# A change to a kernel

A Trainium2 kernel in Tile. Each change is traced through the code before it is run; then its result is given, and at the end why.

## The inputs

The reference program's inputs, by name, type and shape:

~~~text
x: float32 [32, 64, 256]
cond_1024: float32 [32, 256]
L0_cond_W: float32 [256, 512]
L0_cond_b: float32 [256]
L0_cond_alpha: float32 [256]
L0_ffn_W_A: float32 [8, 64, 256]
L0_ffn_W_B: float32 [8, 512, 64]
L0_ffn_W_up: float32 [8, 512, 256]
L0_ffn_W_down: float32 [8, 256, 512]
L1_cond_Wx: float32 [256, 256]
L1_cond_Wh: float32 [256, 256]
L1_cond_b: float32 [256]
L1_ffn_w1: float32 [1024, 256]
L1_ffn_w2: float32 [256, 1024]
~~~

## The kernel

This version passes the check below. Parts that the changes do not touch are left out, as marked.

~~~python
from contextlib import ExitStack
import concourse.bass as bass
import concourse.tile as tile
from concourse import mybir
from concourse._compat import with_exitstack
from concourse.masks import make_identity
F32 = mybir.dt.float32
BF = mybir.dt.bfloat16
I32 = mybir.dt.int32
U32 = mybir.dt.uint32
AF = mybir.ActivationFunctionType
ALU = mybir.AluOpType
AX = mybir.AxisListType
PSUM = bass.MemoryType.PSUM
DRAM = bass.MemoryType.DRAM
SP = mybir.EngineType.SP
P = 128
B, T, D = 32, 64, 256
KC = D // P
TB = 256
NB = B * T // TB
NS = TB // B
TT = TB // P
# ... lines 24 to 42 stand in the diff
HID = 1024
HC = HID // P
EPS = 1e-5
MAGIC = 1.5 * 2.0**23
@with_exitstack
def two_layer_kernel(
    ctx: ExitStack,
    tc: tile.TileContext,
    x_tok: bass.AP,
    x_t: bass.AP,
# ... lines 53 to 66 left out
):
    nc = tc.nc
    const = ctx.enter_context(tc.tile_pool(name="const", bufs=1))
    keep = ctx.enter_context(tc.tile_pool(name="keep", bufs=1))
    blk = ctx.enter_context(tc.tile_pool(name="blk", bufs=3))
    work = ctx.enter_context(tc.tile_pool(name="work", bufs=3))
    small = ctx.enter_context(tc.tile_pool(name="small", bufs=4))
    wts_p = ctx.enter_context(tc.tile_pool(name="wts_p", bufs=WB))
    dram = ctx.enter_context(tc.tile_pool(name="dram", bufs=1, space=DRAM))
    ps_s = ctx.enter_context(tc.tile_pool(name="ps_s", bufs=2, space=PSUM))
    ps_g = ctx.enter_context(tc.tile_pool(name="ps_g", bufs=1, space=PSUM))
    ps_u = ctx.enter_context(tc.tile_pool(name="ps_u", bufs=1, space=PSUM))
    ps_m = ctx.enter_context(tc.tile_pool(name="ps_m", bufs=3, space=PSUM))
    def load(ap, tag, eng=None):
        t = const.tile(list(ap.shape), F32, tag=tag, name=tag)
        (eng or nc.sync).dma_start(out=t, in_=ap)
        return t
    def load_bias(ap, tag):
# ... lines 85 to 113 stand in the diff
    nc.gpsimd.affine_select(
        out=before_f, in_=ones[:, 0:P], pattern=[[1, P]], compare_op=ALU.is_gt,
        fill=0.0, base=0, channel_multiplier=-1,
    )
    before = const.tile([P, P], BF, tag="before", name="before")
    nc.vector.tensor_copy(before, before_f)
    half = const.tile([P, TT, 2], F32, tag="half", name="half")
# ... lines 121 to 157 stand in the diff
        for i in range(3):
            rows = slice(32 * i, 32 * (i + 1))
            nc.vector.tensor_copy(part, t)
            nc.vector.tensor_copy(out3[rows, :], part[rows, :])
# ... lines 162 to 169 stand in the diff
    nc.gpsimd.memset(magic, MAGIC)
    leak1 = const.tile([P, KC], F32, tag="leak1", name="leak1")
# ... lines 172 to 184 stand in the diff
            nc.sync.dma_start(
                out=w_ab[par::2, h * R : (h + 1) * R, 0:WBC].rearrange("q r f -> r q f"),
                in_=w_b[par * R : (par + 1) * R, :, h * WBC : (h + 1) * WBC],
            )
    for kc in range(KC):
        for h in range(2):
            c0 = WBC + kc * P + h * R
            nc.sync.dma_start(
# ... lines 193 to 204 stand in the diff
                nc.tensor.matmul(
# ... lines 206 to 212 stand in the diff
            for kc in range(KC):
                for j in range(G):
                    f = c * P + j * GW
                    nc.tensor.matmul(
                        pst[j * GW : (j + 1) * GW, c, s], w[:, kc, f : f + GW], hp[:, kc, :],
                        start=False, stop=(kc == KC - 1), skip_group_check=True,
                    )
# ... lines 220 to 226 stand in the diff
        s = slice(t * B, (t + 1) * B)
        if t:
            hp = hs[k][:, :, (t - 1) * B : t * B]
        else:
            hp = hs[k - 1][:, :, TB - B : TB] if k else condT
        v = small.tile([P, KC, B], F32, tag="v", name="v")
        nc.vector.tensor_tensor(v, hp, leak, ALU.mult)
        recur(ps1[k], wc, hp, t)
        g = small.tile([P, KC, B], F32, tag="g", name="g")
        nc.scalar.activation(g, ps1[k][:, :, s], AF.Sigmoid)
        gz = small.tile([P, KC, B], F32, tag="gz", name="gz")
        nc.vector.tensor_tensor(gz, g, xT[k][:, :, s], ALU.mult)
        pre = small.tile([P, KC, B], F32, tag="pre", name="pre")
        nc.vector.tensor_tensor(pre, gz, v, ALU.add)
        nc.scalar.activation(hs[k][:, :, s], pre, AF.Tanh)
# ... lines 242 to 275 stand in the diff
            bestf.unsqueeze(2).to_broadcast([P, TT * 2, E]), ALU.is_equal,
        )
# ... lines 278 to 292 stand in the diff
            for u in range(tt):
                nc.tensor.matmul(pr[:, tt, :], ones_b, both[:, u, :], start=False, stop=False)
            nc.tensor.matmul(pr[:, tt, :], before, both[:, tt, :], start=False, stop=True)
        for tt in range(TT):
            nc.vector.tensor_tensor(taken, taken, both[:, tt, :], ALU.add)
        row = small.tile([P, TT, E], F32, tag="row", name="row")
        nc.vector.tensor_tensor(row, pr, ebase.unsqueeze(1).to_broadcast([P, TT, E]), ALU.add)
        mine = small.tile([P, TT * 2, E], F32, tag="mine", name="mine")
        mine4 = mine.rearrange("p (t i) e -> p t i e", t=TT)
        for i in range(2):
            nc.vector.tensor_tensor(mine4[:, :, i, :], sel4[:, :, i, :], row, ALU.mult)
        slot = small.tile([P, TT * 2], I32, tag="slot", name="slot")
        slot_f = small.tile([P, TT * 2], F32, tag="slot_f", name="slot_f")
# ... lines 306 to 316 stand in the diff
            out=xg_rows[:, :],
            out_offset=bass.IndirectOffsetOnAxis(ap=slot, axis=0),
            in_=rows, in_offset=None, bounds_check=E * REG - 1, oob_is_err=True,
        )
        for _, other in scatters + [(k, z) for z in spare]:
            tc.declare_no_dep(s.ins, other.ins, reason="rows of their own")
        for k0, other in fetches:
# ... lines 324 to 330 stand in the diff
            return
# ... lines 332 to 388 stand in the diff
    wab, wue, wde, xg, xgT, ghT, aT, ys = {}, {}, {}, {}, {}, {}, {}, {}
# ... lines 390 to 400 stand in the diff
        f = nc.sync.dma_start(out=xg[i], in_=xg_rows[bass.ds(r_i, P), :])
        for k0, other in scatters:
            if k0 > k:
                tc.declare_no_dep(f.ins, other.ins, reason="a tile that was full before")
        if k < NB - 1:
            for other in behind + spare:
                tc.declare_no_dep(f.ins, other.ins, reason="a tile that was full before")
        fetches.append((k, f))
        wab[i] = wts_p.tile([P, WBC + WAC], F32, tag="wab", name=f"wab{i}")
        nc.sync.dma_start(out=wab[i], in_=w_ab[bass.ds(e_i, 1)].rearrange("o p c -> (o p) c"))
        wue[i] = wts_p.tile([P, KC, F], F32, tag="wue", name=f"wue{i}")
# ... lines 412 to 414 left out
    def t_turn(i):
        pt = ps_m.tile([P, KC, P], F32, tag="m", name="ptx")
# ... lines 417 to 420 left out
    def t_gh(i):
        pt = ps_m.tile([P, P], F32, tag="m", name="pgh")
        for kc in range(KC):
# ... lines 424 to 459 left out
    def t_down(i):
        y = ps_m.tile([P, D], F32, tag="m", name="y")
        for f in range(FC):
            nc.tensor.matmul(
                y, aT[i][:, f, :], wde[i][:, f, :],
                start=(f == 0), stop=(f == FC - 1),
            )
            if f == 1:
                yield
        ys[i] = work.tile([P, D], F32, tag="ys", name=f"ys{i}")
        nc.scalar.activation(ys[i], y, AF.Identity, scale=xg[i][:, D + 1 : D + 2])
# ... lines 471 to 477 stand in the diff
        stores.append(s)
    def tiles():
        loaded = 0
        for j in range(-2, NT + 1):
            while ready[0] < min(j + 3, NT):
                yield None
            while loaded < min(j + 1 + AHEAD, ready[0]):
                t_load(loaded)
                loaded += 1
            if 0 <= j < NT:
                t_g(j)
                yield 0.7
                for _ in t_up(j):
                    yield 0.9
                yield 0.9
# ... lines 493 to 498 stand in the diff
                for _ in t_down(j - 1):
                    yield 0.9
                yield 0.9
    acc, yk = {}, {}
    def fetch(k):
        acc[k] = wts_p.tile([P, TT, D], F32, tag="wab", name=f"acc{k}")
        nc.sync.dma_start(out=acc[k], in_=x_tok[:, k])
        yk[k] = wts_p.tile([P, 2, TT, D], F32, tag="wde", name=f"yk{k}")
        for i in range(2):
            r0 = i * B * T + k * TB
            nc.sync.dma_start(
                out=yk[k][:, i], in_=yd_rows[r0 : r0 + TB, :].rearrange("(t p) d -> p t d", p=P)
            )
    def combine(k):
        for i in range(2):
            nc.vector.tensor_tensor(acc[k], acc[k], yk[k][:, i], ALU.add)
    ps2 = {}
    xn, pre2 = {}, {}
    def x_turn(k):
        xn[k] = work.tile([P, KC, TB], F32, tag="xn", name="xn", bufs=2)
        pt = ps_m.tile([P, KC, TB], F32, tag="m", name="pt")
        for c in range(KC):
            for tt in range(TT):
                nc.tensor.transpose(
                    pt[:, c, tt * P : (tt + 1) * P], acc[k][:, tt, c * P : (c + 1) * P], ident
                )
        nc.scalar.activation(xn[k], pt, AF.Copy)
# ... lines 526 to 533 stand in the diff
        s = slice(t * B, (t + 1) * B)
        if t:
            hp = hs2[k][:, :, (t - 1) * B : t * B]
        else:
            hp = hs2[k - 1][:, :, TB - B : TB] if k else condT
        recur(ps2[k], wh, hp, t)
# ... lines 540 to 547 stand in the diff
        pm = ps_m.tile([P, 1], F32, tag="m", name="pm")
        nc.tensor.matmul(pm, ones[:, 0:P], part, start=True, stop=True)
        s = const.tile([P, 1], F32, tag=f"s_{name}", name=f"s_{name}")
        nc.vector.tensor_scalar(s, pm, 1.0 / (P * n1 * n2), EPS, ALU.mult, ALU.max)
        inv = small.tile([P, 1], F32, tag="inv", name="inv")
        nc.vector.reciprocal(inv, s)
        q = const.tile([P, n1, n2], BF, tag=f"q_{name}", name=f"q_{name}")
        wq[name] = q if name == "w1" else q.rearrange("p k (a d) -> p (k a) d", d=D)
        ws_[name] = s
        yield
        nc.vector.tensor_scalar(src, src, inv, 1.0, ALU.mult, ALU.min)
        yield
        nc.vector.tensor_scalar(src, src, -1.0, MAGIC, ALU.max, ALU.add)
        yield
        nc.vector.tensor_scalar(q, src, -MAGIC, None, ALU.add)
        yield
    def scales(am, s_w, tag):
        n = am.shape[1]
        nc.vector.tensor_scalar(am, am, EPS, None, ALU.max)
        sc = small.tile([P, n], F32, tag=f"qs{tag}", name="qs")
        nc.vector.reciprocal(sc, am)
        nc.vector.tensor_scalar(sc, sc, 127.0, None, ALU.mult)
        dq = small.tile([P, n], F32, tag=f"dq{tag}", name="dq")
        nc.vector.tensor_scalar(dq, am, 1.0 / 127.0, s_w, ALU.mult, ALU.mult)
        return sc, dq
    def integers(r, src, sc, tag):
        n = src.shape[-1]
        nc.scalar.activation(r, src, AF.Identity, bias=magic, scale=sc)
# ... lines 576 to 640 stand in the diff
                pass
    def pull(g, cost):
        while cost > 0:
            c = next(g, None)
            if c is None:
# ... lines 646 to 714 stand in the diff
    xs = i["x"].transpose(1, 0, 2).reshape(B * T, D)
    return {
        "x_tok": xs.reshape(NB, TT, P, D).transpose(2, 0, 1, 3),
        "x_t": xs.reshape(NB, TB, KC, P).transpose(3, 0, 2, 1),
        "cond_t": split(i["cond_1024"].T, KC),
        "w_c": split(i["L0_cond_W"].T, 2 * KC),
        "b_c": i["L0_cond_b"].reshape(1, D),
        "alpha": i["L0_cond_alpha"].reshape(KC, P).T,
        "w_a": split(i["L0_ffn_W_A"].reshape(E * R, D).T, KC),
# ... lines 724 to 732 left out
def kernel(**inputs):
# ... lines 734 to 739 left out
    for name, a in _layouts({k: _np.asarray(v) for k, v in inputs.items()}).items():
        a = _np.ascontiguousarray(a)
        arrays[f"in_{name}_dram"] = a
        args.append(nc.dram_tensor(f"in_{name}_dram", a.shape, F32, kind="ExternalInput").ap())
    args.append(nc.dram_tensor("out_dram", (B * T, D), F32, kind="ExternalOutput").ap())
# ... lines 745 to 749 left out
~~~

## The check

Each version is built for the chip and then run in the instruction-level simulator with its race detector on. The run must end, and the outputs must be finite and agree with the reference within bounds. A version can fail by a data race, a semaphore race, a deadlock, NaN or inf, wrong values, a read of memory that it has not written, or a refusal by the build. The simulator fills memory that was never written with NaN and refuses most reads of bytes that still belong to an earlier tile. Tile gives a tile its slot at its first write; tiles of one tag take their slots in the order in which the code first writes them, while other ready work may be reordered; a deadlock over slots is found when the kernel is built. The race detector takes semaphore waits and drains, with what follows from them, as order. Queue order serves between TensorE's matmuls and transposes, except in the row-tile case below; on another engine it does not order a compute instruction's write after an earlier compute instruction's read, whatever the distance. It also counts as data races, when nothing orders them, two engines on one PSUM bank and 32-partition quadrant, reads included; two matmuls from different row tiles of one tiling mode into one bank and quadrant; and two Pool instructions in which different Q7 cores both read or both write the same 16 partitions, the cores being counted from each operand's start partition. A wait on an engine's compute instruction covers its earlier compute instructions. Most reads of SBUF or PSUM bytes last written under another tensor's name are refused, padding included.

## Change 1, to the kernel above

~~~diff
--- before.py
+++ after.py
@@ -24,19 +24,20 @@
 E, R, F = 8, 64, 512
 FC = F // P
 NTT = NB * TT
-ZR = TB + P
-REG = B * T + P
+JT = B * T // P + 1
+REG = (JT + 1) * P
 NT = (2 * B * T - E) // P + E
 DONE = [max(0, 2 * TB // P * (k + 1) - E + 1) for k in range(NB - 1)] + [NT]
-NS_T = NT - 2 * B * T // P
-ROWS = E * REG + NS_T * P
+ROWS = E * REG
 RW = D + 2
-YROWS = 2 * B * T + (E + NS_T) * P
+YROWS = 2 * B * T
 G = 4
 GW = P // G
 WBC = F // 2
 WAC = KC * P
-STEP = 1.6
+STEP = 1.5
+LAG = 5
+WARM = 0.22
 AHEAD = 3
 WB = AHEAD + 2
 XB = AHEAD + 4
@@ -85,29 +86,28 @@
         t = const.tile([3 * 32, D], F32, tag=tag, name=tag)
         nc.vector.memset(t, 0.0)
         for i in range(3):
-            nc.gpsimd.dma_start(out=t[32 * i : 32 * i + 1, :], in_=ap)
+            nc.sync.dma_start(out=t[32 * i : 32 * i + 1, :], in_=ap)
         return t
     xT = {}
     def load_xT(k):
         xT[k] = blk.tile([P, KC, TB], F32, tag="xT", name=f"xT{k}")
         nc.sync.dma_start(out=xT[k], in_=x_t[:, k])
+    warm_in = const.tile([P, 512], BF, tag="warm_in", name="warm_in")
+    nc.vector.memset(warm_in, 0.0)
+    ones = const.tile([P, TB], F32, tag="ones", name="ones")
+    nc.vector.memset(ones, 1.0)
     wc = load(w_c, "wc")
     load_xT(0)
-    condT = load(cond_t, "condT", nc.gpsimd)
-    bc3 = load_bias(b_c, "bc")
-    al = load(alpha, "al", nc.gpsimd)
+    condT = load(cond_t, "condT", nc.scalar)
+    bc1 = load(b_c, "bc1", nc.scalar)
+    al = load(alpha, "al", nc.scalar)
     load_xT(1)
     wa = load(w_a, "wa")
-    wx = load(w_x, "wx")
-    wh = load(w_h, "wh")
-    bh3 = load_bias(b_h, "bh")
-    w1f = load(w1, "wf", nc.gpsimd)
+    bc3 = load_bias(b_c, "bc")
     ident = const.tile([P, P], F32, tag="ident", name="ident")
     make_identity(nc, ident)
     ident_b = const.tile([P, P], BF, tag="identb", name="ident_b")
     nc.vector.tensor_copy(ident_b, ident)
-    ones = const.tile([P, TB], F32, tag="ones", name="ones")
-    nc.gpsimd.memset(ones, 1.0)
     ones_b = const.tile([P, P], BF, tag="onesb", name="ones_b")
     nc.gpsimd.memset(ones_b, 1.0)
     before_f = const.tile([P, P], F32, tag="before_f", name="before_f")
@@ -121,37 +121,20 @@
     nc.gpsimd.memset(half, 0.5)
     eid = const.tile([P, E], F32, tag="eid", name="eid")
     ebase = const.tile([P, E], F32, tag="ebase", name="ebase")
-    tno = const.tile([1, NT], F32, tag="tno", name="tno")
-    tnoP = const.tile([1, NT], F32, tag="tnoP", name="tnoP")
-    given = keep.tile([1, E], F32, tag="given", name="given")
-    base = keep.tile([1, E + 1], F32, tag="base", name="base")
-    cum = keep.tile([1, E + 1], F32, tag="cum", name="cum")
+    jno = const.tile([P, JT, E], F32, tag="jno", name="jno")
+    pno = const.tile([P, 1], F32, tag="pno", name="pno")
+    left = keep.tile([P, JT, E], F32, tag="left", name="left")
     htok = keep.tile([P, NTT, 2, RW], F32, tag="htok", name="htok")
-    zrow = keep.tile([P, E, RW], F32, tag="zrow", name="zrow")
-    zsp = [wts_p.tile([P, RW], F32, tag="xg", name="zsp", bufs=XB) for _ in range(NS_T)]
-    def more_constants():
-        nc.gpsimd.iota(eid, [[1, E]], channel_multiplier=0, allow_small_or_imprecise_dtypes=True)
-        nc.gpsimd.iota(ebase, [[REG, E]], channel_multiplier=0, allow_small_or_imprecise_dtypes=True)
-        nc.gpsimd.iota(tno, [[1, NT]], channel_multiplier=0, allow_small_or_imprecise_dtypes=True)
-        nc.gpsimd.iota(tnoP, [[P, NT]], channel_multiplier=0, allow_small_or_imprecise_dtypes=True)
-        nc.gpsimd.memset(given, 0.0)
-        nc.gpsimd.iota(
-            base, [[REG, E + 1]], channel_multiplier=0, allow_small_or_imprecise_dtypes=True
-        )
-        nc.gpsimd.memset(cum, 0.0)
-        nc.gpsimd.iota(
-            htok[:, :, :, D].bitcast(I32), [[P, NTT], [B * T, 2]], channel_multiplier=1
-        )
-        nc.gpsimd.memset(zrow, 0.0)
-        nc.gpsimd.iota(
-            zrow[:, :, D].bitcast(I32), [[P, E]], base=2 * B * T, channel_multiplier=1
-        )
-        for i, z in enumerate(zsp):
-            nc.gpsimd.memset(z, 0.0)
-            nc.gpsimd.iota(
-                z[:, D : D + 1].bitcast(I32), [[0, 1]], base=2 * B * T + (E + i) * P,
-                channel_multiplier=1,
-            )
+    zrow = keep.tile([P, RW], F32, tag="zrow", name="zrow")
+    free = dict(allow_small_or_imprecise_dtypes=True)
+    nc.gpsimd.iota(eid, [[1, E]], channel_multiplier=0, **free)
+    nc.gpsimd.iota(ebase, [[REG, E]], channel_multiplier=0, **free)
+    nc.gpsimd.iota(htok[:, :, :, D].bitcast(I32), [[P, NTT], [B * T, 2]], channel_multiplier=1)
+    nc.gpsimd.iota(jno, [[1, JT], [0, E]], channel_multiplier=0, **free)
+    nc.gpsimd.iota(pno, [[0, 1]], channel_multiplier=1, **free)
+    nc.gpsimd.memset(left, 1.0)
+    nc.gpsimd.memset(zrow, 0.0)
+    nc.gpsimd.iota(zrow[:, D : D + 1].bitcast(I32), [[0, 1]], base=YROWS, channel_multiplier=0)
     def split3(t, tag):
         out3 = const.tile([3 * 32, D], BF, tag=f"{tag}3", name=f"{tag}3")
         part = small.tile([3 * 32, D], BF, tag="part3", name="part3", bufs=1)
@@ -162,8 +145,6 @@
             if i < 2:
                 nc.vector.tensor_tensor(t, t, part, ALU.subtract)
         return out3
-    bc3 = split3(bc3, "bc")
-    bh3 = split3(bh3, "bh")
     ones3 = const.tile([3 * 32, TB], BF, tag="ones3", name="ones3")
     nc.vector.memset(ones3, 1.0)
     magic = const.tile([P, 1], F32, tag="magic", name="magic")
@@ -172,13 +153,8 @@
     nc.vector.tensor_scalar(leak1, al, -1.0, 1.0, ALU.mult, ALU.add)
     leak = const.tile([P, KC, B], F32, tag="leak", name="leak")
     nc.vector.tensor_copy(leak, leak1.unsqueeze(2).to_broadcast([P, KC, B]))
-    more_constants()
     xg_rows = dram.tile([ROWS, RW], F32, tag="xg_rows", name="xg_rows")
     yd_rows = dram.tile([YROWS, D], F32, tag="yd_rows", name="yd_rows")
-    spare = [
-        nc.sync.dma_start(out=xg_rows[E * REG + i * P : E * REG + (i + 1) * P, :], in_=z)
-        for i, z in enumerate(zsp)
-    ]
     w_ab = dram.tile([E, P, WBC + WAC], F32, tag="w_ab", name="w_ab")
     for par in range(2):
         for h in range(2):
@@ -193,12 +169,23 @@
                 out=w_ab[:, :, c0 : c0 + R].rearrange("e p r -> p e r"),
                 in_=wa[:, kc, :].rearrange("p (e r) -> p e r", e=E),
             )
+    spare = [nc.sync.dma_start(out=xg_rows[JT * P : (JT + 1) * P, :], in_=zrow)]
+    wx = load(w_x, "wx")
+    wh = load(w_h, "wh")
+    bh3 = load_bias(b_h, "bh")
+    w1f = load(w1, "w1f")
+    w2f = load(w2.rearrange("p (k a) d -> p k (a d)", k=KC), "w2f")
+    def warm(us):
+        idle = ps_m.tile([P, 512], F32, tag="m", name="idle")
+        for _ in range(max(1, round(us / WARM))):
+            nc.tensor.matmul(idle, warm_in[:, 0:P], warm_in, start=True, stop=True)
     hs, hs2 = {}, {}
-    def prefill(pst, w, w0, bias3, src):
+    def prefill(pst, w, w0, bias, src):
+        lhs, rhs = bias
         for c in range(KC):
             cols = slice(c * P, (c + 1) * P)
             nc.tensor.matmul(
-                pst[:, c, :], bias3[:, cols], ones3,
+                pst[:, c, :], lhs[:, cols], rhs,
                 start=(c == 0), stop=False, skip_group_check=True,
             )
             for kc in range(KC):
@@ -206,7 +193,7 @@
                     pst[:, c, :], w[:, w0 + kc, cols], src[:, kc, :],
                     start=False, stop=(kc == KC - 1), skip_group_check=True,
                 )
-                yield 0.55
+                yield 0.4
     def recur(pst, w, hp, t):
         s = slice(t * B, (t + 1) * B)
         for c in range(KC):
@@ -220,7 +207,24 @@
     ps1 = {}
     def pre1(k):
         ps1[k] = ps_s.tile([P, KC, TB], F32, tag="s1", name=f"s1_{k}")
-        yield from prefill(ps1[k], wc, KC, bc3, xT[k])
+        yield from prefill(ps1[k], wc, KC, (bc3, ones3), xT[k])
+    def pre1_first():
+        ps1[0] = ps_s.tile([P, KC, TB], F32, tag="s1", name="s1_0")
+        for s in (slice(0, B), slice(B, TB)):
+            for c in range(KC):
+                cols = slice(c * P, (c + 1) * P)
+                nc.tensor.matmul(
+                    ps1[0][:, c, s], bc1[:, cols], ones[0:1, s],
+                    start=(c == 0 and s.start == 0), stop=False, skip_group_check=True,
+                )
+                for kc in range(KC):
+                    nc.tensor.matmul(
+                        ps1[0][:, c, s], wc[:, KC + kc, cols], xT[0][:, kc, s],
+                        start=False, stop=(kc == KC - 1), skip_group_check=True,
+                    )
+                    if s.start and kc:
+                        yield 0.8
+            yield 0.0
     def step1(k, t):
         if t == 0:
             hs[k] = blk.tile([P, KC, TB], F32, tag="hs", name=f"hs{k}")
@@ -242,34 +246,42 @@
     taken = keep.tile([P, E], BF, tag="taken", name="taken")
     nc.gpsimd.memset(taken, 0.0)
     scatters, fetches, zeros = [], [], []
-    def route(k):
-        sc = small.tile([P, TT, E], F32, tag="sc", name="sc")
-        for tt in range(TT):
-            cols = slice(tt * P, (tt + 1) * P)
-            pg = ps_m.tile([P, E * R], F32, tag="m", name="pg")
-            for kc in range(KC):
-                nc.tensor.matmul(
-                    pg, hs[k][:, kc, cols], wa[:, kc, :],
-                    start=(kc == 0), stop=(kc == KC - 1),
-                )
-                if kc == 0:
-                    yield 0.9
-            sq = work.tile([P, E, R], F32, tag="sq", name="sq", bufs=2)
-            nc.scalar.activation(sq, pg.rearrange("p (e r) -> p e r", e=E), AF.Square)
-            nc.vector.tensor_reduce(sc[:, tt, :], sq, AX.X, ALU.add)
-            yield 0.9
-        top = small.tile([P, TT, E], F32, tag="top", name="top")
-        best = small.tile([P, TT, E], U32, tag="best", name="best")
-        for tt in range(TT):
-            nc.vector.max(top[:, tt, :], sc[:, tt, :])
-            nc.vector.max_index(best[:, tt, :], top[:, tt, :], sc[:, tt, :])
+    sc, top, best = {}, {}, {}
+    def score(k, tt):
+        if tt == 0:
+            sc[k] = small.tile([P, TT, E], F32, tag="sc", name="sc")
+            top[k] = small.tile([P, TT, E], F32, tag="top", name="top")
+            best[k] = small.tile([P, TT, E], U32, tag="best", name="best")
+        cols = slice(tt * P, (tt + 1) * P)
+        pg = ps_m.tile([P, E * R], F32, tag="m", name="pg")
+        for kc in range(KC):
+            nc.tensor.matmul(
+                pg, hs[k][:, kc, cols], wa[:, kc, :],
+                start=(kc == 0), stop=(kc == KC - 1),
+            )
+            if kc == 0:
+                yield 0.86
+        sq = work.tile([P, E, R], F32, tag="sq", name="sq", bufs=2)
+        nc.scalar.activation(sq, pg.rearrange("p (e r) -> p e r", e=E), AF.Square)
+        nc.vector.tensor_reduce(sc[k][:, tt, :], sq, AX.X, ALU.add)
+        nc.vector.max(top[k][:, tt, :], sc[k][:, tt, :])
+        nc.vector.max_index(best[k][:, tt, :], top[k][:, tt, :], sc[k][:, tt, :])
+        yield 0.86
+        pt = ps_m.tile([P, D], F32, tag="m", name="pth")
+        for c in range(KC):
+            nc.tensor.transpose(pt[:, c * P : (c + 1) * P], hs[k][:, c, cols], ident)
+        nc.scalar.activation(
+            htok[:, k * TT + tt, :, 0:D], pt.unsqueeze(1).to_broadcast([P, 2, D]), AF.Copy
+        )
+        yield 0.35
+    def place(k):
         root = small.tile([P, TT, 2], F32, tag="root", name="root")
-        nc.gpsimd.tensor_tensor(root, top[:, :, 0:2], half, ALU.pow)
+        nc.gpsimd.tensor_tensor(root, top[k][:, :, 0:2], half, ALU.pow)
         dif = small.tile([P, TT, 2], F32, tag="dif", name="dif")
         for i in range(2):
             nc.gpsimd.tensor_tensor(dif[:, :, i], root[:, :, i], root[:, :, 1 - i], ALU.subtract)
         bestf = small.tile([P, TT * 2], F32, tag="bestf", name="bestf")
-        nc.vector.tensor_copy(bestf.rearrange("p (t i) -> p t i", t=TT), best[:, :, 0:2])
+        nc.vector.tensor_copy(bestf.rearrange("p (t i) -> p t i", t=TT), best[k][:, :, 0:2])
         sel = small.tile([P, TT * 2, E], F32, tag="sel", name="sel")
         nc.vector.tensor_tensor(
             sel, eid.unsqueeze(1).to_broadcast([P, TT * 2, E]),
@@ -278,15 +290,7 @@
         both = small.tile([P, TT, E], BF, tag="both", name="both")
         sel4 = sel.rearrange("p (t i) e -> p t i e", t=TT)
         nc.vector.tensor_tensor(both, sel4[:, :, 0, :], sel4[:, :, 1, :], ALU.add)
-        for tt in range(TT):
-            cols = slice(tt * P, (tt + 1) * P)
-            pt = ps_m.tile([P, D], F32, tag="m", name="pth")
-            for c in range(KC):
-                nc.tensor.transpose(pt[:, c * P : (c + 1) * P], hs[k][:, c, cols], ident)
-            nc.scalar.activation(
-                htok[:, k * TT + tt, :, 0:D], pt.unsqueeze(1).to_broadcast([P, 2, D]), AF.Copy
-            )
-            yield 0.8
+        yield 0.0
         pr = ps_m.tile([P, TT, E], F32, tag="m", name="prk")
         for tt in range(TT):
             nc.tensor.matmul(pr[:, tt, :], ones_b, taken, start=True, stop=False)
@@ -306,11 +310,12 @@
         nc.vector.tensor_reduce(slot_f, mine, AX.X, ALU.add)
         nc.vector.tensor_copy(slot, slot_f)
         nc.scalar.activation(htok[:, k * TT : (k + 1) * TT, :, D + 1], dif, AF.Sigmoid)
-        yield 0.8
         for tt in range(TT):
             for i in range(2):
                 j = tt * 2 + i
                 scatter(k, htok[:, k * TT + tt, i, :], slot[:, j : j + 1])
+        yield 0.3
+        make_table(k)
         yield 0.1
     def scatter(k, rows, slot):
         s = nc.gpsimd.indirect_dma_start(
@@ -324,7 +329,8 @@
             if k0 < k:
                 tc.declare_no_dep(s.ins, other.ins, reason="tiles that were full before")
         scatters.append((k, s))
-    tables, first, ready = {}, [], [0]
+    tables, first, ready, since, now = {}, [], [0], [], [0]
+    behind = []
     def make_table(k):
         m = DONE[k] - ready[0]
         if not m:
@@ -332,57 +338,48 @@
         pc = ps_m.tile([P, E], F32, tag="m", name="pc")
         nc.tensor.matmul(pc, ones_b, taken, start=True, stop=True)
         last = k == NB - 1
-        te = small.tile([1, E], F32, tag="te", name="te")
+        if last:
+            write_zeros(pc)
+        te = small.tile([P, E], F32, tag="te", name="te")
         up = 0.5 - 0.5 / P
-        nc.vector.tensor_scalar(te, pc[0:1, :], 1.0 / P, up if last else -up, ALU.mult, ALU.add)
+        nc.vector.tensor_scalar(te, pc, 1.0 / P, up if last else -up, ALU.mult, ALU.add)
         nc.vector.tensor_scalar(te, te, MAGIC, -MAGIC, ALU.add, ALU.add)
-        nc.vector.tensor_tensor(te, te, given, ALU.subtract)
-        nc.vector.tensor_tensor_scan(cum[:, 1:], ones[0:1, 0:E], te, 0.0, ALU.mult, ALU.add)
-        step = small.tile([1, E], F32, tag="step", name="step")
-        nc.vector.tensor_tensor(step, base[:, 1:], base[:, 0:E], ALU.subtract)
-        nc.vector.scalar_tensor_tensor(step, te, -float(P), step, ALU.mult, ALU.add)
-        past = small.tile([1, m, E], F32, tag="past", name="past")
-        nc.vector.tensor_tensor(
-            past, cum[:, 1:].unsqueeze(1).to_broadcast([1, m, E]),
-            tno[:, 0:m].unsqueeze(2).to_broadcast([1, m, E]), ALU.is_le,
+        av = small.tile([P, JT, E], F32, tag="av", name="av", bufs=2)
+        nc.vector.tensor_tensor(av, jno, te.unsqueeze(1).to_broadcast([P, JT, E]), ALU.is_lt)
+        nc.vector.tensor_tensor(av, av, left, ALU.mult)
+        nth = small.tile([P, JT * E], F32, tag="nth", name="nth", bufs=2)
+        avf = av.rearrange("p j e -> p (j e)")
+        nc.vector.tensor_tensor_scan(nth, ones[:, 0 : JT * E], avf, 0.0, ALU.mult, ALU.add)
+        past = small.tile([P, JT * E], F32, tag="past", name="past", bufs=2)
+        nc.vector.tensor_scalar(past, nth, pno, None, ALU.is_le)
+        at = small.tile([P, 1], F32, tag="at", name="at")
+        nc.vector.tensor_reduce(at, past, AX.X, ALU.add)
+        j = small.tile([P, 1], F32, tag="j", name="j")
+        nc.vector.tensor_scalar(j, at, 1.0 / E, -0.5 + 0.5 / E, ALU.mult, ALU.add)
+        nc.vector.tensor_scalar(j, j, MAGIC, -MAGIC, ALU.add, ALU.add)
+        tab = small.tile([P, 2], F32, tag="tab", name="tab")
+        nc.vector.scalar_tensor_tensor(tab[:, 0:1], j, -float(E), at, ALU.mult, ALU.add)
+        nc.vector.tensor_scalar(j, j, float(P), None, ALU.mult)
+        nc.vector.scalar_tensor_tensor(
+            tab[:, 1:2], tab[:, 0:1], float(REG), j, ALU.mult, ALU.add
         )
-        tab = small.tile([1, 2, m], F32, tag="tab", name="tab")
-        nc.vector.tensor_reduce(tab[:, 0, :], past, AX.X, ALU.add)
-        nc.vector.tensor_tensor(past, past, step.unsqueeze(1).to_broadcast([1, m, E]), ALU.mult)
-        nc.vector.tensor_reduce(tab[:, 1, :], past, AX.X, ALU.add)
-        nc.vector.scalar_tensor_tensor(
-            tab[:, 1, :], tnoP[:, 0:m], base[:, 0:1], tab[:, 1, :], ALU.add, ALU.add
-        )
-        nc.vector.tensor_scalar(tab[:, 0, :], tab[:, 0, :], float(E - 1), None, ALU.min)
-        tables[k] = keep.tile([1, 2, m], I32, tag=f"table{k}", name=f"table{k}")
+        tables[k] = keep.tile([P, 2], I32, tag=f"table{k}", name=f"table{k}")
         nc.vector.tensor_copy(tables[k], tab)
-        if k == NB - 2:
-            zslot = small.tile([1, E], I32, tag="zslot", name="zslot", bufs=1)
-            nc.vector.tensor_tensor(zslot, pc[0:1, :], ebase[0:1, :], ALU.add)
-            zeros.extend(range(E))
-            zeros.append(zslot)
         if not last:
-            nc.vector.tensor_scalar(cum, cum, float(m), None, ALU.min)
-            used = small.tile([1, E], F32, tag="used", name="used")
-            nc.vector.tensor_tensor(used, cum[:, 1:], cum[:, 0:E], ALU.subtract)
-            nc.vector.tensor_tensor(given, given, used, ALU.add)
-            nc.vector.scalar_tensor_tensor(
-                base[:, 0:E], used, float(P), base[:, 0:E], ALU.mult, ALU.add
-            )
+            nc.vector.scalar_tensor_tensor(avf, nth, float(m), avf, ALU.is_le, ALU.mult)
+            nc.vector.tensor_tensor(left, left, av, ALU.subtract)
         first.extend((k, j) for j in range(m))
+        since.extend([now[0]] * m)
         ready[0] = DONE[k]
-    behind = []
-    def write_zeros(n):
-        for _ in range(min(n, len(zeros) - 1)):
-            e = zeros.pop(0)
+    def write_zeros(counts):
+        zslot = small.tile([1, E], I32, tag="zslot", name="zslot", bufs=1)
+        nc.vector.tensor_tensor(zslot, counts[0:1, :], ebase[0:1, :], ALU.add)
+        for e in range(E):
             r_e = nc.values_load(
-                zeros[-1][0:1, e : e + 1], [SP], min_val=e * REG, max_val=e * REG + B * T - TB,
-                skip_runtime_bounds_check_because="a count of at most the tokens before",
-            )
-            z = nc.sync.dma_start(
-                out=xg_rows[bass.ds(r_e, ZR), :].rearrange("(q p) d -> p q d", p=P),
-                in_=zrow[:, e, :].unsqueeze(1).to_broadcast([P, ZR // P, RW]),
-            )
+                zslot[0:1, e : e + 1], [SP], min_val=e * REG, max_val=e * REG + B * T,
+                skip_runtime_bounds_check_because="a count of at most all tokens",
+            )
+            z = nc.sync.dma_start(out=xg_rows[bass.ds(r_e, P), :], in_=zrow)
             for other in [x for _, x in scatters + fetches] + behind + spare:
                 tc.declare_no_dep(z.ins, other.ins, reason="rows nobody had so far")
             behind.append(z)
@@ -390,11 +387,11 @@
     def t_load(i):
         k, j = first[i]
         e_i = nc.values_load(
-            tables[k][0:1, 0, j : j + 1], [SP], min_val=0, max_val=E - 1,
-            skip_runtime_bounds_check_because="held to E - 1 when the table is made",
+            tables[k][j : j + 1, 0:1], [SP], min_val=0, max_val=E - 1,
+            skip_runtime_bounds_check_because="a remainder of a division by E",
         )
         r_i = nc.values_load(
-            tables[k][0:1, 1, j : j + 1], [SP], min_val=0, max_val=ROWS - P,
+            tables[k][j : j + 1, 1:2], [SP], min_val=0, max_val=ROWS - P,
             skip_runtime_bounds_check_because="tiles start in a region or in the spare one",
         )
         xg[i] = wts_p.tile([P, RW], F32, tag="xg", name=f"xg{i}", bufs=XB)
@@ -471,7 +468,7 @@
         s = nc.gpsimd.indirect_dma_start(
             out=yd_rows[:, :],
             out_offset=bass.IndirectOffsetOnAxis(ap=xg[i][:, D : D + 1].bitcast(I32), axis=0),
-            in_=ys[i][:, :], in_offset=None, bounds_check=YROWS - 1, oob_is_err=True,
+            in_=ys[i][:, :], in_offset=None, bounds_check=YROWS - 1, oob_is_err=False,
         )
         for other in stores:
             tc.declare_no_dep(s.ins, other.ins, reason="rows of their own, or read by nobody")
@@ -493,6 +490,8 @@
             if 0 <= j + 1 < NT:
                 t_gh(j + 1)
             if j + 2 < NT:
+                while now[0] < since[j + 2] + LAG:
+                    yield None
                 t_turn(j + 2)
             yield 0.9
             if 0 <= j - 1:
@@ -526,8 +525,38 @@
     def x_mm(k, i):
         if i == 0:
             ps2[k] = ps_s.tile([P, KC, TB], F32, tag="s1", name=f"s2_{k}")
-            pre2[k] = prefill(ps2[k], wx, 0, bh3, xn[k])
+            pre2[k] = prefill(ps2[k], wx, 0, (bh3, ones3), xn[k])
         next(pre2[k], None)
+    def x_first():
+        xn[0] = work.tile([P, KC, TB], F32, tag="xn", name="xn", bufs=2)
+        ps2[0] = ps_s.tile([P, KC, TB], F32, tag="s1", name="s2_0")
+        def turn(tt):
+            s = slice(tt * P, (tt + 1) * P)
+            pt = ps_m.tile([P, KC, P], F32, tag="m", name="pt")
+            for c in range(KC):
+                nc.tensor.transpose(pt[:, c, :], acc[0][:, tt, c * P : (c + 1) * P], ident)
+            nc.scalar.activation(xn[0][:, :, s], pt, AF.Copy)
+        def mm(s):
+            for c in range(KC):
+                cols = slice(c * P, (c + 1) * P)
+                nc.tensor.matmul(
+                    ps2[0][:, c, s], bh3[:, cols], ones3[:, s],
+                    start=(c == 0 and s.start == 0), stop=False, skip_group_check=True,
+                )
+                for kc in range(KC):
+                    nc.tensor.matmul(
+                        ps2[0][:, c, s], wx[:, kc, cols], xn[0][:, kc, s],
+                        start=False, stop=(kc == KC - 1), skip_group_check=True,
+                    )
+        turn(0)
+        warm(0.44)
+        mm(slice(0, B))
+        yield
+        mm(slice(B, P))
+        yield
+        turn(1)
+        yield
+        mm(slice(P, TB))
     def step2(k, t):
         if t == 0:
             hs2[k] = blk.tile([P, KC, TB], F32, tag="hs", name=f"hs2_{k}")
@@ -540,8 +569,6 @@
         nc.scalar.activation(hs2[k][:, :, s], ps2[k][:, :, s], AF.Tanh)
     wq, ws_ = {}, {}
     def quant_w(name, src):
-        if src is None:
-            src = load(w2.rearrange("p (k a) d -> p k (a d)", k=KC), "wf", nc.gpsimd)
         n1, n2 = src.shape[1], src.shape[2]
         part = small.tile([P, 1], F32, tag="part", name="part")
         nc.vector.tensor_reduce(part, src, AX.XY, ALU.add, apply_absolute_value=True)
@@ -576,65 +603,65 @@
         q = work.tile([P, n], BF, tag=f"q{tag}", name="q", bufs=2)
         nc.vector.tensor_scalar(q, r, -MAGIC, 127.0, ALU.add, ALU.min)
         return q
-    h1, dq1, q1, q1T, q2, dq2, am2, q2T = {}, {}, {}, {}, {}, {}, {}, {}
-    def a_in(k):
-        ph = ps_m.tile([P, TT, D], F32, tag="m", name="ph")
-        for tt in range(TT):
-            for c in range(KC):
-                nc.tensor.transpose(
-                    ph[:, tt, c * P : (c + 1) * P], hs2[k][:, c, tt * P : (tt + 1) * P], ident
+    h1, dq1, q1, q1T, q2, dq2, q2T = {}, {}, {}, {}, {}, {}, {}
+    def half_of(u):
+        return u // TT, u % TT
+    def a_in(u):
+        k, tt = half_of(u)
+        ph = ps_m.tile([P, D], F32, tag="m", name="ph")
+        for c in range(KC):
+            nc.tensor.transpose(
+                ph[:, c * P : (c + 1) * P], hs2[k][:, c, tt * P : (tt + 1) * P], ident
+            )
+        am = small.tile([P, 1], F32, tag="ama", name="am")
+        nc.vector.tensor_reduce(am, ph, AX.X, ALU.max, apply_absolute_value=True)
+        sc, dq1[u] = scales(am, ws_["w1"], "a")
+        r = work.tile([P, D], F32, tag="ra", name="r", bufs=2)
+        q1[u] = integers(r, ph, sc, "a")
+    def a_turn(u):
+        pt = ps_m.tile([P, KC, P], BF, tag="m", name="ptb")
+        for c in range(KC):
+            nc.tensor.transpose(pt[:, c, :], q1[u][:, c * P : (c + 1) * P], ident_b)
+        q1T[u] = work.tile([P, KC, P], BF, tag="qTa", name="qT", bufs=2)
+        nc.vector.tensor_scalar(q1T[u], pt, -128.0, None, ALU.max)
+    am2 = {}
+    def a_mm(u):
+        h1[u] = wts_p.tile([P, HID], F32, tag="wue", name="h1")
+        am2[u] = small.tile([P, HID // 512], F32, tag="amb", name="am")
+        pm = ps_g.tile([P, HID // 512, 512], F32, tag="g", name="pm1")
+        for o in range(HID // 512):
+            cols = slice(o * 512, (o + 1) * 512)
+            for kc in range(KC):
+                nc.tensor.matmul(
+                    pm[:, o, :], q1T[u][:, kc, :], wq["w1"][:, kc, cols],
+                    start=(kc == 0), stop=(kc == KC - 1),
                 )
-        am = small.tile([P, TT], F32, tag="ama", name="am")
-        nc.vector.tensor_reduce(am, ph, AX.X, ALU.max, apply_absolute_value=True)
-        sc, dq1[k] = scales(am, ws_["w1"], "a")
-        r = work.tile([P, TT, D], F32, tag="ra", name="r", bufs=1)
-        q1[k] = [integers(r[:, tt], ph[:, tt], sc[:, tt : tt + 1], "a") for tt in range(TT)]
-    def a_turn(k):
-        pt = ps_m.tile([P, TT, KC, P], BF, tag="m", name="ptb")
-        for tt in range(TT):
-            for c in range(KC):
-                nc.tensor.transpose(pt[:, tt, c, :], q1[k][tt][:, c * P : (c + 1) * P], ident_b)
-        q1T[k] = work.tile([P, TT, KC, P], BF, tag="qTa", name="qT", bufs=2)
-        nc.vector.tensor_scalar(q1T[k], pt, -128.0, None, ALU.max)
-    def a_mm(k, tt, o):
-        if o == 0:
-            h1[k, tt] = wts_p.tile([P, HID], F32, tag="wue", name="h1")
-            pm1[0] = ps_g.tile([P, HID // 512, 512], F32, tag="g", name="pm1")
-        cols = slice(o * 512, (o + 1) * 512)
-        for kc in range(KC):
-            nc.tensor.matmul(
-                pm1[0][:, o, :], q1T[k][:, tt, kc, :], wq["w1"][:, kc, cols],
-                start=(kc == 0), stop=(kc == KC - 1),
-            )
-        nc.scalar.activation(
-            h1[k, tt][:, cols], pm1[0][:, o, :], AF.Gelu, scale=dq1[k][:, tt : tt + 1]
-        )
-    pm1 = [None]
-    def b_max(k, tt):
-        am2[k, tt] = small.tile([P, 1], F32, tag="amb", name="am")
-        nc.vector.tensor_reduce(
-            am2[k, tt], h1[k, tt], AX.X, ALU.max, apply_absolute_value=True
-        )
-    def b_int(k, tt):
-        sc, dq2[k, tt] = scales(am2[k, tt], ws_["w2"], "b")
-        q2[k, tt] = integers(h1[k, tt], h1[k, tt], sc, "b")
-    def b_turn(k, tt):
+            nc.scalar.activation(h1[u][:, cols], pm[:, o, :], AF.Gelu, scale=dq1[u])
+            nc.vector.tensor_reduce(
+                am2[u][:, o : o + 1], h1[u][:, cols], AX.X, ALU.max, apply_absolute_value=True
+            )
+    def b_int(u):
+        am = small.tile([P, 1], F32, tag="amc", name="am")
+        nc.vector.tensor_tensor(am, am2[u][:, 0:1], am2[u][:, 1:2], ALU.max)
+        sc, dq2[u] = scales(am, ws_["w2"], "b")
+        q2[u] = integers(h1[u], h1[u], sc, "b")
+    def b_turn(u):
         pt = ps_m.tile([P, HC, P], BF, tag="m", name="ptb")
         for c in range(HC):
-            nc.tensor.transpose(pt[:, c, :], q2[k, tt][:, c * P : (c + 1) * P], ident_b)
-        q2T[k, tt] = work.tile([P, HC, P], BF, tag="qTb", name="qT", bufs=2)
-        nc.vector.tensor_scalar(q2T[k, tt], pt, -128.0, None, ALU.max)
-    def b_mm(k, tt):
+            nc.tensor.transpose(pt[:, c, :], q2[u][:, c * P : (c + 1) * P], ident_b)
+        q2T[u] = work.tile([P, HC, P], BF, tag="qTb", name="qT", bufs=2)
+        nc.vector.tensor_scalar(q2T[u], pt, -128.0, None, ALU.max)
+    def b_mm(u):
+        k, tt = half_of(u)
         po = ps_u.tile([P, D], F32, tag="u", name="po")
         for c in range(HC):
             nc.tensor.matmul(
-                po, q2T[k, tt][:, c, :], wq["w2"][:, c, :],
+                po, q2T[u][:, c, :], wq["w2"][:, c, :],
                 start=(c == 0), stop=(c == HC - 1),
             )
         o = work.tile([P, D], F32, tag="o", name="o")
-        nc.vector.scalar_tensor_tensor(o, po, dq2[k, tt], acc[k][:, tt, :], ALU.mult, ALU.add)
-        r0 = k * TB + tt * P
-        nc.sync.dma_start(out=out[r0 : r0 + P, :], in_=o)
+        nc.vector.scalar_tensor_tensor(o, po, dq2[u], acc[k][:, tt, :], ALU.mult, ALU.add)
+        nc.sync.dma_start(out=out[u * P : (u + 1) * P, :], in_=o)
     def run(*gens):
         for g in gens:
             for _ in g:
@@ -646,69 +673,111 @@
                 break
             cost -= c
         return cost
-    tile_s = tiles()
-    run(pre1(0))
-    for k in range(NB + 1):
-        if k + 2 < NB:
-            load_xT(k + 2)
-        routing = route(k - 1) if k else None
-        ahead = pre1(k + 1) if k + 1 < NB else iter(())
-        t = 0
-        while t < NS if k < NB else routing:
-            left = STEP
-            if k < NB:
-                step1(k, t)
-            if routing:
-                left = pull(routing, 0.8)
-                if left > 0:
-                    make_table(k - 1)
-                    routing = None
-                left += STEP - 0.8
-            write_zeros(2)
-            if t % 2:
-                left -= 0.5 - pull(ahead, 0.5)
-            pull(tile_s, left)
-            t += 1
-        if routing:
-            run(routing)
-            make_table(k - 1)
-        if k == NB - 1:
-            write_zeros(E)
-    def slowly(*gens):
-        for g in gens:
-            for _ in g:
-                for _ in range(8):
-                    yield
-    quants = slowly(quant_w("w1", w1f), quant_w("w2", None))
-    for _ in tile_s:
-        next(quants, None)
-    run(quants)
-    BESIDE = [
-        [(b_int, -2, 1), (a_in, -1)],
-        [(b_turn, -2, 0), (x_turn, 1)],
-        [(a_turn, -1), (b_mm, -2, 0)],
-        [(a_mm, -1, 0, 0), (b_turn, -2, 1), (x_mm, 1, 0)],
-        [(a_mm, -1, 0, 1), (x_mm, 1, 1)],
-        [(a_mm, -1, 1, 0), (b_mm, -2, 1), (b_max, -1, 0)],
-        [(a_mm, -1, 1, 1), (x_mm, 1, 2), (b_int, -1, 0)],
-        [(x_mm, 1, 3), (b_max, -1, 1), (combine, 2)],
-    ]
-    fetch(0)
-    fetch(1)
-    combine(0)
-    x_turn(0)
-    for i in range(2 * KC):
-        x_mm(0, i)
-    combine(1)
-    for k in range(NB + 2):
-        if k + 2 < NB:
-            fetch(k + 2)
-        for t in range(NS):
-            if k < NB:
+    def issue():
+        nonlocal bc3, bh3
+        tile_s = tiles()
+        pre_a = pre1_first()
+        warm(3.3)
+        next(pre_a)
+        for k in range(NB + 1):
+            if k + 2 < NB:
+                load_xT(k + 2)
+            ahead = pre1(k + 1) if k + 1 < NB else iter(())
+            placing = place(k - 1) if k else iter(())
+            for t in range(NS if k < NB else 5):
+                if k < NB:
+                    step1(k, t)
+                now[0] += 1
+                if t == 0:
+                    routing = score(k - 1, 1) if k else iter(())
+                if t == 2:
+                    run(routing)
+                    next(placing, None)
+                if t == 4 and k < NB:
+                    routing = score(k, 0)
+                left = pull(pre_a, STEP)
+                if t in (3, 4):
+                    next(placing, None)
+                    left -= 0.2
+                if k == 0 and t == 0:
+                    bc3 = split3(bc3, "bc")
+                if k == 0 and t == 6:
+                    bh3 = split3(bh3, "bh")
+                if k or t:
+                    left -= 0.4 - pull(ahead, 0.4)
+                left = pull(routing, left)
+                left = pull(tile_s, left)
+                if left > 0.2 and ready[0] < 9:
+                    warm(left - 0.2)
+            run(placing)
+            run(ahead)
+        def slowly(*gens):
+            for g in gens:
+                for _ in g:
+                    for _ in range(8):
+                        yield
+        quants = slowly(quant_w("w1", w1f), quant_w("w2", w2f))
+        now[0] += LAG
+        for _ in tile_s:
+            now[0] += 1
+            next(quants, None)
+        run(quants)
+        U = [[], []]
+        U[0] = [
+            [(b_mm, -3), (a_in, -1)],
+            [(x_mm, 1, 0), (b_int, -2)],
+            [(a_turn, -1), (x_mm, 1, 1)],
+            [(a_mm, -1), (b_turn, -2)],
+        ]
+        U[1] = [
+            [(b_mm, -3), (a_in, -1)],
+            [(x_mm, 1, 2), (combine, 2), (b_int, -2)],
+            [(a_turn, -1), (x_mm, 1, 3)],
+            [(a_mm, -1), (b_turn, -2), (x_turn, 2)],
+        ]
+        fetch(0)
+        fetch(1)
+        warm(9.0)
+        combine(0)
+        first_x = x_first()
+        next(first_x)
+        combine(1)
+        for k in range(NB):
+            if k + 2 < NB:
+                fetch(k + 2)
+            for t in range(NS):
                 step2(k, t)
-            for what, off, *rest in BESIDE[t]:
-                if 0 <= k + off < NB:
-                    what(k + off, *rest)
+                if k == 0 and t < 3:
+                    next(first_x, None)
+                if k == 0 and t == 3:
+                    x_turn(1)
+                if k == 0 and t > 3:
+                    x_mm(1, t - 4)
+                u = k * TT + t // 4
+                for what, off, *rest in U[u % 2][t % 4]:
+                    if what in (x_mm, combine, x_turn):
+                        if k + off < NB and (k or what is not x_mm):
+                            what(k + off, *rest)
+                    elif u + off >= 0:
+                        what(u + off)
+        u = NB * TT
+        a_in(u - 1)
+        b_mm(u - 3)
+        b_int(u - 2)
+        warm(1.3)
+        a_turn(u - 1)
+        warm(0.44)
+        a_mm(u - 1)
+        b_turn(u - 2)
+        warm(0.66)
+        b_mm(u - 2)
+        b_int(u - 1)
+        warm(2.64)
+        b_turn(u - 1)
+        warm(0.66)
+        b_mm(u - 1)
+    with tc.manual_schedule(engines={mybir.EngineType.PE}):
+        issue()
 def _layouts(i):
     def split(a, n):
         return a.reshape(n, P, *a.shape[1:]).swapaxes(0, 1)
~~~

### Trace

1. Hunks, in order.
- Constants: JT = 17, REG = 2304, NT = 39, ROWS = 18432, YROWS = 4096, DONE = [0, 1, 5, 9, 13, 17, 21, 39].
- Loads: new `warm_in`, `bc1`, `w2f` with its own tag; `ones` is written by VectorE; queues change.
- Table constants: `jno`, `pno`, `left`, one `zrow` [128, 258] with index column YROWS.
- `split3` calls move into `issue`; `spare` goes to rows JT*P of `xg_rows`; `warm` takes tag "m".
- `pre1_first` and `x_first` fill "s1" tiles by column slices.
- `route` splits into `score` and `place`; `make_table` works on 128 partitions; `write_zeros` runs on the last block only.
- `t_load` reads `tables[k][j : j + 1, ...]`; `t_down` gets `oob_is_err=False`; `tiles` gets LAG.
- The second layer goes by half blocks u; TensorE comes under `tc.manual_schedule`.

2. Accumulation in `pre1_first`. `ps1[0]` is [128, 2, 256] fp32, 2 KiB, one bank. Only the first matmul has `start=True`. The Trainium skill, "PSUM — Partial Sum Buffer", states that this clears the bits of the bank on the quadrants written, here all four. Each later bias matmul meets clear bits in its own columns and overwrites; the rest add. The second slice is pulled at 0.8 a piece against 1.5: c = 0 and c = 1 are both issued at t = 0, before `step1(0, 1)` adds into columns 32..63. `x_first` issues `mm(slice(B, P))` at t = 0 and `mm(slice(P, TB))` at t = 2, ahead of steps 1 and 4. Operands `bc1[:, cols]` and `ones[0:1, s]` are both fp32 on partition 0.

3. `bc3` and `bh3`. Is the fp32 `bc3` paired with bf16 `ones3`? `pre1(1)` is a generator; its body first runs at `pull(ahead, 0.4)`, guarded by `if k or t`, so at t = 1, after `bc3 = split3(bc3, "bc")` at t = 0. `bh3` is rebound at k = 0, t = 6, long before `x_first`.

4. `score` and `place` order. `score(k, 0)` is made at t = 4 and reads columns 0..127, steps 0..3. At the next t = 0 `routing` is replaced, so the old one must be spent. It has three yields, 0.86, 0.86, 0.35; `pull` advances at least once whenever `left` > 0, and `left` is 0.9 or more at t = 4..7. The `htok` copy is issued by t = 6. `run(routing)` at t = 2 finishes `score(k-1, 1)` before `place`. `place` advances at t = 2, 3, 4, so `make_table` runs at t = 4, also for k = 8 with `range(5)`.

5. The new table. `at` on partition p counts flat positions with `nth <= p`, the index of available tile p+1. With at = 8j + e, `at/8 - 0.4375` lies within j ± 0.4375 and rounds to j. If fewer tiles exist, at = 136, j = 17, e = 0, row 2176, which `spare` wrote as `xg_rows[2176:2304]`. `ones[:, 0:136]` fits 256 columns. Full tiles after block k number at least 4(k+1) − 7 = DONE[k]. On the last block m = 18; ceilings sum to at most 39, so all remain covered. `write_zeros` covers rows from e*REG + count, at most 2048 + 128 = 2176, below the spare rows. `left`, `jno`, `pno` are written before use.

6. Removed zero writes. Zeros now come after the last scatter in code, at rows past each final count, disjoint from scattered rows. Last-block fetches keep their dependency on `behind` and `spare`, since the exemption is under `if k < NB - 1`. Earlier fetches touch full tiles only.

7. Padding rows. They carry index 4096, above `bounds_check=4095`, with `oob_is_err=False`. Whether such rows are dropped, the Trainium skill does not say; the flag names that behaviour. All 4096 rows of `yd_rows` are written once by real tokens.

8. `values_load` from partition j, up to 17. The bytes are written by `tensor_copy(tables[k], tab)` on all 128 partitions. On the start partition of a sequencer load the Trainium skill does not say.

9. Pool neighbours. The iotas and memsets now stand together on distinct tiles, except `memset(zrow)` followed by the iota into its column D; both start at partition 0 with 128 partitions, so the same cores hold the same partitions. `condT`, `bc1`, `al` move to the ACT queue as plain fp32 copies, legal for HWDGE.

10. SBUF. New per partition: `w2f` 8192 B, `warm_in` 1024, `bc1` 1024, `jno` and `left` 1088, `av`/`nth`/`past` 3264: 14592 B. Freed: `zrow` 7224 B, `qTa` 1024, `past`/`tab` about 2800; `ra` is equal. Net about +3.5 KiB; the expert weight tiles are partly in lines left out, so no total can be formed.

11. `warm`. `idle` is [128, 512] fp32, one bank, never read; `warm_in` is memset first. It takes an "m" slot and frees it after its own matmuls. In `x_first`, `pt` is read by the ScalarE copy only, with 3 slots.

12. Slots under fixed TensorE order, first layer. "s1" has 2: `ps1[k+1]` needs `ps1[k-1]` released, whose readers precede it. "hs" has 3: `hs[k]` is last read at t ≤ 2 of block k+1. With LAG, loads run to j + 3 while `wab[j-1]`..: iteration j loads tiles up to j+3, and tile j−1 is still to go through `t_down`: five live "wde" tiles, WB = 5. Tile j−2 finished in the previous iteration. "xg" has 7.

13. Slots, second layer. `fetch(k+2)` stands at the start of block k. `acc[k-2]` is last read by `b_mm(2k-3)` at u = 2k, t = 0, after the fetch in code. Live tiles are k−2..k+2, five, in 5 "wab" slots; `acc[k-3]` was finished at u = 2k−2. It fits exactly. "xn" has 2: `x_turn(k+2)` at t = 7 needs `xn[k]`, read in block k−1; for k = 0 `xn[0]` ends at t = 2. `xn[1]` is read by `x_mm(1, 0..3)` at t = 4..7. `combine(k+2)` at t = 5 precedes `x_turn(k+2)`. `ps2[k+1]` at t = 1 needs `ps2[k-1]`, done.

14. Half-block chain. For half v: `a_in` at u = v+1 slot 0, after steps 0..3 or 4..7; `a_turn` slot 2; `a_mm` slot 3; `b_int` at v+2 slot 1; `b_turn` slot 3; `b_mm` at v+3 slot 0. The tail runs a_in(15), b_mm(13), b_int(14) and the rest; `a_mm(14)` ran at u = 15 and `b_turn(13)` too. `dq1` and `dq2` have 4 slots under tags "dqa", "dqb". In `a_mm`, `pm[:, o, :]` are separate banks, read by ScalarE only. In `a_in`, VectorE then ScalarE read `ph`; the second needs `sc`, which derives from the first. In `make_table`, `pc` is read by VectorE alone.

15. Weighing. No step led to a certain fault. Open are SBUF space, the `values_load` off partition 0, and the out-of-bounds stores. The riskiest new access is the `t_down` scatter with index 4096, closed by `oob_is_err=False`; next is the spare fetch at row 2176, closed by the `spare` DMA. The forecast is a pass, with a build refusal as the likeliest alternative.

Verdict before the run: it passes the check (chance of passing: 66 in 100).

### Result

The version passed the check.

## Why change 1 passed

A near version failed with a data race:

~~~text
RaceCondition: Single-core race (core 0)
WRITE(yd_rows_149) without proper synchronization with prior op WRITE(yd_rows_149) that updates DMASW2_49 to 128, but this WRITE only waited on DMASW2_49 >= 112. Both are SDMA packets (numbered per (queue, engine) ring, over the whole run, in the order their producers registered them): prior is packet #58 on SWDGE queue 0 (qPoolDynamic) engine 15; current is packet #59 on SWDGE queue 0 (qPoolDynamic) engine 8: different SDMA engines of one queue, and nothing but a waited semaphore orders packets across engines. Remedy: wait the earlier DMA's semaphore before issuing the later one, or keep ever [cut]
[cut]
~~~

From that version to this one:

~~~diff
--- before.py
+++ after.py
@@ -31,5 +31,5 @@
 ROWS = E * REG
 RW = D + 2
-YROWS = 2 * B * T + P
+YROWS = 2 * B * T
 G = 4
 GW = P // G
@@ -135,5 +135,5 @@
     nc.gpsimd.memset(left, 1.0)
     nc.gpsimd.memset(zrow, 0.0)
-    nc.gpsimd.iota(zrow[:, D : D + 1].bitcast(I32), [[0, 1]], base=2 * B * T, channel_multiplier=1)
+    nc.gpsimd.iota(zrow[:, D : D + 1].bitcast(I32), [[0, 1]], base=YROWS, channel_multiplier=0)
     def split3(t, tag):
         out3 = const.tile([3 * 32, D], BF, tag=f"{tag}3", name=f"{tag}3")
@@ -469,5 +469,5 @@
             out=yd_rows[:, :],
             out_offset=bass.IndirectOffsetOnAxis(ap=xg[i][:, D : D + 1].bitcast(I32), axis=0),
-            in_=ys[i][:, :], in_offset=None, bounds_check=YROWS - 1, oob_is_err=True,
+            in_=ys[i][:, :], in_offset=None, bounds_check=YROWS - 1, oob_is_err=False,
         )
         for other in stores:
~~~

The weak place is the scatter in `t_down`, where padding rows leave with the real ones. The stores are freed from one another by `tc.declare_no_dep(s.ins, other.ins, reason="rows of their own, or read by nobody")`, so Tile draws no dependency between them for a `yd_rows` row that two stores share, and such a row is a race wherever nothing else orders the two. The kernel before the change avoided that with `(E + NS_T) * P` extra rows, a distinct range for each zero tile.

This change shrinks the padding to one `zrow`. The near version gave it indices `2 * B * T` plus the partition, 4096..4223, inside `YROWS = 2 * B * T + P`. Every expert's padding and every spare tile aimed at those 128 rows. The message reports two writes of `yd_rows` from SDMA engines 15 and 8 of one SWDGE queue; the pair is likely two `t_down` stores of padding. The rule is in the message and agrees with the Trainium skill, "DMA: Bandwidth & Descriptors": across SDMA engines, only a waited completion semaphore orders the packets of two DMAs.

Here `base=YROWS, channel_multiplier=0` gives all padding index 4096, beyond `bounds_check=YROWS - 1`, and `oob_is_err=False` lets those rows fall away. What remains are the `htok` indices, 0..4095, each stored once, so the declared independence is true. How the chip treats the dropped rows: not run.

The trace in hindsight. Step 7 decided it: padding index 4096 is out of bounds, every real row is written once. The trace never tied this to the unordered stores. Step 4 holds in "`left` is 0.9 or more at t = 4..7": for k = 0, `pre_a` gives both its pieces of 0.8 at t = 0 and 0.0 at t = 1, and at t = 4 `left` is 1.5 − 0.2 − 0.4 = 0.9, the floor. Steps 7, 8 rested on unstated behaviour, steps 10, 12 on left-out lines. The pass settles SBUF space, the `values_load` off partition 0 and the dropped rows for the build and simulator.

To carry over. When a change merges or renumbers the padding rows of indirect scatters that are exempted by `declare_no_dep`, list the destination rows of all the stores and check that no in-bounds row is named twice, even a row that nobody reads.
